# A change to a kernel

A Trainium2 kernel in raw Bass. Each change is traced through the code before it is run; then its result is given, and at the end why.

## The inputs

The reference program's inputs, by name, type and shape:

~~~text
x: float32 [64, 128, 128]
adj: float32 [64, 128, 128]
L0_gnn_w_se: float32 [3, 128]
L0_gnn_b_se: float32 [3]
L0_gnn_conv1_w: float32 [128, 128, 1]
L0_gnn_bn1_g: float32 [128]
L0_gnn_bn1_b: float32 [128]
L0_gnn_bn1_m: float32 [128]
L0_gnn_bn1_v: float32 [128]
L0_gnn_conv2_w: float32 [128, 128, 17]
L0_gnn_bn2_g: float32 [128]
L0_gnn_bn2_b: float32 [128]
L0_gnn_bn2_m: float32 [128]
L0_gnn_bn2_v: float32 [128]
L0_gnn_w_msg: float32 [128, 128]
L0_gnn_b_msg: float32 [128]
L0_gnn_w_ih: float32 [384, 256]
L0_gnn_b_ih: float32 [384]
L0_gnn_w_hh: float32 [384, 128]
L0_gnn_b_hh: float32 [384]
L0_ffn_gamma: float32 [128]
L0_ffn_beta: float32 [128]
L0_ffn_Wr: float32 [128, 8]
L0_ffn_br: float32 [8]
L0_ffn_W1: float32 [8, 128, 256]
L0_ffn_b1: float32 [8, 256]
L0_ffn_W2: float32 [8, 256, 128]
L0_ffn_b2: float32 [8, 128]
L1_gnn_W_q: float32 [128, 128]
L1_gnn_W_k: float32 [128, 128]
L1_gnn_W_v: float32 [128, 128]
L1_gnn_W_e: float32 [8, 1]
L1_gnn_W_o: float32 [128, 128]
L1_ffn_ln1_w: float32 [128]
L1_ffn_ln2_w: float32 [128]
L1_ffn_wq: float32 [128, 128]
L1_ffn_wk: float32 [64, 128]
L1_ffn_wv: float32 [64, 128]
L1_ffn_wo: float32 [128, 128]
L1_ffn_router_w: float32 [8, 128]
L1_ffn_w1: float32 [8, 341, 128]
L1_ffn_w2: float32 [8, 128, 341]
L1_ffn_w3: float32 [8, 341, 128]
~~~

## The kernel

This version passes the check below. Parts that the changes do not touch are left out, as marked.

~~~python
from contextlib import ExitStack
import numpy as np
import concourse.bass as bass
from concourse import mybir
F32 = mybir.dt.float32
F32R = mybir.dt.float32r
BF16 = mybir.dt.bfloat16
ALU = mybir.AluOpType
ACT = mybir.ActivationFunctionType
AX = mybir.AxisListType
B, N, D = 64, 128, 128
GB = 4
NG = B // GB
W = GB * N
# ... lines 15 to 22 left out
COLS = ["bn1_g", "bn1_b", "bn1_m", "bn1_v", "bn2_g", "bn2_b", "bn2_m", "bn2_v",
        "bi_r", "bi_z", "bi_n", "bh_r", "bh_z", "bh_n", "gamma", "beta", "ln1", "ln2"]
COL = {n: i for i, n in enumerate(COLS)}
NCOL = len(COLS) + 2 * E
# ... lines 27 to 33 stand in the diff
    step(NG - 1, 1)
def rise(g, k, per):
    return g * per + (k + 1)
def reached(g, k, per):
# ... lines 38 to 49 stand in the diff
    return t.matmul(out, w_lo, x_hi, start=False, stop=stop)
def f(ap):
    return ap.bitcast(F32)
def four(ap):
    return ap.rearrange("p (b n) -> p b n", b=GB)
def along(ap, shape):
    return ap.unsqueeze(ap.ndim).to_broadcast(shape)
def layer_norm_stats(v, sg, x_sb, g, stats, mv):
    for b in range(GB):
        i = v.bn_stats(stats[:, b, 0:6], x_sb[:, bass.ds(GB * g + b, 1), :].rearrange("p a d -> p (a d)"))
    i.then_inc(sg["stats"], 1)
    m0, q0, m1, q1, msum, mdif, qsum = (stats[:, :, k] for k in (1, 2, 4, 5, 6, 7, 8))
    v.wait_ge(sg["stats"], g + 1)
# ... lines 63 to 67 left out
    v.tensor_scalar(mv[:, 0, :], msum, 0.5, None, ALU.mult).then_inc(sg["squared"], 1)
    v.wait_ge(sg["squared"], g + 1)
    v.scalar_tensor_tensor(mv[:, 1, :], qsum, 1.0 / D, mdif, ALU.mult, ALU.add).then_inc(sg["mean_var"], 1)
# ... lines 71 to 75 left out
def layer0_gnn(nc, io, x_sb, c):
    with ExitStack() as ctx:
        def sb(name, shape, dt=F32):
            return ctx.enter_context(nc.sbuf_tensor("g0_" + name, shape, dt))
        bank = [ctx.enter_context(nc.psum_tensor(f"g0_bank{i}", [128, W], F32)) for i in range(8)]
        p_back, p_conv, p_s, p_adjT, p_msg, p_r, p_z, p_hn = bank
        p_front, p_dist = p_s, p_s
# ... lines 83 to 95 left out
        stats, mv = sb("stats", [128, GB, 9]), sb("mv", [128, 2, GB])
        rstd = sb("rstd", [128, GB])
        xn = sb("xn", [128, GB, D])
        xc = sb("xc", [128, 2, W])
        xcb = sb("xcb", [128, 2, W])
        xc_hi, xc_lo = sb("xc_hi", [128, W], F32R), sb("xc_lo", [128, W], F32R)
# ... lines 102 to 104 left out
        s3, s3sq = sb("s3", [3, W]), sb("s3sq", [3, W])
        ex, am = sb("ex", [128, W]), sb("am", [128, W])
        msg_pre, msg = sb("msg_pre", [128, W]), sb("msg", [128, W])
        cv = sb("cv", [128, W])
        cv_hi, cv_lo = sb("cv_hi", [128, W], F32R), sb("cv_lo", [128, W], F32R)
        nmp_hi, nmp_lo = sb("nmp_hi", [128, W], F32R), sb("nmp_lo", [128, W], F32R)
        tr, tz = sb("tr", [128, W]), sb("tz", [128, W])
        hn, pre_n, nn = sb("hn", [128, W]), sb("pre_n", [128, W]), sb("nn", [128, W])
        dx, upd = sb("dx", [128, W]), sb("upd", [128, W])
# ... lines 114 to 120 stand in the diff
        def _(q):
            q.dma_start(small_raw[:, :], io["small0"]).then_inc(sg["weights"], 16)
            q.dma_start(w_msg[:, :], io["w_msg"]).then_inc(sg["weights"], 16)
            q.dma_start(b_msg[:, :], io["b_msg"]).then_inc(sg["weights"], 16)
# ... lines 125 to 138 left out
        def _(t):
            def transpose_in(g):
                t.wait_ge(sg["xn"], g + 1)
                if has(g - 1):
                    t.wait_ge(sg["ex"], g)
                for b in range(GB):
                    i = t.transpose(p_front[:, bass.ts(b, N)], xn[:, b, :], c["ident"][:, :])
                i.then_inc(sg["xT"], 1)
# ... lines 147 to 155 left out
            def step(g, par):
                t.wait_ge(sg["xc_hi"], g + 1)
                t.wait_ge(sg["xc_lo"], g + 1)
                if has(g - 1):
                    t.wait_ge(sg["cv"], g)
                mm3(t, p_conv[:, :], *w(0), xc_hi[:, :], xc_lo[:, :]).then_inc(sg["conv1"], 1)
                t.matmul(p_s[0:3, :], w_se[:, :], xc[:, par, :], start=True, stop=True).then_inc(sg["s_out"], 1)
# ... lines 163 to 181 left out
                mm3(t, p_hn[:, :], *w(9), xc_hi[:, :], xc_lo[:, :]).then_inc(sg["gates_x"], 1)
# ... lines 183 to 222 left out
        def _(a):
            def evacuate_in(g, par):
                a.wait_ge(sg["xT"], g + 1)
                if has(g - 2):
                    a.wait_ge(sg["zx"], g - 1)
                if has(g - 2):
                    a.wait_ge(sg["dx"], g - 1)
                a.activation(xc[:, par, :], p_front[:, :], ACT.Copy).then_inc(sg["xc"], 1)
                if has(g - 1):
                    a.wait_ge(sg["gates_x"], g)
                a.activation(xc_hi[:, :], p_front[:, :], ACT.Copy).then_inc(sg["xc_hi"], 1)
# ... lines 234 to 279 left out
        def _(v):
            def split_in(g, par):
                v.wait_ge(sg["xc"], g + 1)
                v.wait_ge(sg["xc_hi"], g + 1)
                if has(g - 1):
                    v.wait_ge(sg["gates_x"], g)
                v.tensor_tensor(xc_lo[:, :], xc[:, par, :], f(xc_hi[:, :]), ALU.subtract).then_inc(sg["xc_lo"], 1)
# ... lines 287 to 289 left out
            def front_norm(g):
                v.wait_ge(sg["mean_var"], g + 1)
                v.wait_ge(sg["rstd"], g + 1)
                if has(g - 1):
                    v.wait_ge(sg["xT"], g)
                normalise(v, x_sb, g, mv, rstd, xn).then_inc(sg["xn"], 1)
# ... lines 296 to 312 left out
            def add_back(g):
                v.wait_ge(sg["upT"], g + 1)
                xg = x_sb[:, bass.ds(GB * g, GB), :]
                v.tensor_tensor(xg, xg, four(p_back[:, :]), ALU.add).then_inc(sg["added"], 1)
# ... lines 317 to 356 left out
            v.tensor_tensor(bn1_scale, c["col"]("bn1_g"), tmp[:, 0:1], ALU.mult).then_inc(sg["prep_vec"], 1)
            v.tensor_tensor(bn2_scale, c["col"]("bn2_g"), tmp[:, 1:2], ALU.mult).then_inc(sg["prep_vec"], 1)
            v.wait_ge(sg["prep_vec"], 3)
            v.tensor_tensor(bn1_shift, c["col"]("bn1_m"), bn1_scale, ALU.mult)
            v.tensor_tensor(bn2_shift, c["col"]("bn2_m"), bn2_scale, ALU.mult).then_inc(sg["prep_vec"], 1)
            v.wait_ge(sg["prep_vec"], 4)
            v.tensor_tensor(bn1_shift, c["col"]("bn1_b"), bn1_shift, ALU.subtract)
            v.tensor_tensor(bn2_shift, c["col"]("bn2_b"), bn2_shift, ALU.subtract).then_inc(sg["prep_vec"], 1)
            v.tensor_tensor(half_br, c["col"]("bi_r"), c["col"]("bh_r"), ALU.add)
            v.tensor_tensor(half_bz, c["col"]("bi_z"), c["col"]("bh_z"), ALU.add).then_inc(sg["prep_vec"], 1)
            v.tensor_scalar(half_bhn, c["col"]("bh_n"), 0.5, None, ALU.mult).then_inc(sg["prep_vec"], 1)
# ... lines 368 to 383 left out
        def _(p):
            def front(g):
                p.wait_ge(sg["mean_var"], g + 1)
                p.tensor_tensor(rstd[:, :], mv[:, 1, :], c["ln_eps"][:, 0:GB], ALU.add).then_inc(sg["var_eps"], 1)
                p.wait_ge(sg["var_eps"], g + 1)
                p.tensor_tensor(rstd[:, :], rstd[:, :], c["minus_half"][:, 0:GB], ALU.pow).then_inc(sg["rstd"], 1)
            def shifted(g, par):
                p.wait_ge(sg["xc"], g + 1)
                if has(g - 2):
                    p.wait_ge(sg["cv"], g - 1)
                p.tensor_tensor(xcb[:, par, :], xc[:, par, :], bn2_shift.to_broadcast([128, W]), ALU.add).then_inc(sg["xcb"], 1)
            def gru_diff(g, par):
# ... lines 396 to 398 left out
                p.tensor_tensor(dx[:, :], xc[:, par, :], nn[:, :], ALU.subtract).then_inc(sg["dx"], 1)
# ... lines 400 to 405 left out
            p.tensor_scalar(tmp[:, 0:1], c["col"]("bn1_v"), LN_EPS, None, ALU.add)
            p.tensor_scalar(tmp[:, 1:2], c["col"]("bn2_v"), LN_EPS, None, ALU.add).then_inc(sg["prep_pool"], 1)
# ... lines 408 to 414 left out
def ranks(v, sem, g, base, per, logits, gt, eq, rank, tri):
# ... lines 416 to 418 left out
    v.tensor_tensor(eq, other, mine, ALU.is_equal).then_inc(sem, 1)
    v.wait_ge(sem, rise(g, base, per))
    v.tensor_tensor(eq, eq, tri, ALU.mult).then_inc(sem, 1)
    v.wait_ge(sem, rise(g, base + 1, per))
    v.tensor_tensor(gt, gt, eq, ALU.add).then_inc(sem, 1)
    v.wait_ge(sem, rise(g, base + 2, per))
    v.tensor_reduce(rank, gt, AX.X, ALU.add).then_inc(sem, 1)
def layer0_ffn(nc, io, x_sb, c):
    with ExitStack() as ctx:
        def sb(name, shape, dt=F32):
            return ctx.enter_context(nc.sbuf_tensor("f0_" + name, shape, dt))
        bank = [ctx.enter_context(nc.psum_tensor(f"f0_bank{i}", [128, W], F32)) for i in range(8)]
        p_h, p_wb, p_y, p_front, p_back = bank[0:2], bank[2:4], bank[4:6], bank[6], bank[7]
# ... lines 432 to 441 left out
        stats, mv, rstd = sb("stats", [128, GB, 9]), sb("mv", [128, 2, GB]), sb("rstd", [128, 4, GB])
        xn = sb("xn", [128, GB, D])
        xc = sb("xc", [128, W])
        xc_hi, xc_lo = sb("xc_hi", [128, 2, W], F32R), sb("xc_lo", [128, 2, W], F32R)
# ... lines 446 to 451 left out
        wT = sb("wT", [2 * E, 2, W], F32R)
        h, hw = sb("h", [128, 2, W]), sb("hw", [128, 4, W])
        h_hi, h_lo = sb("h_hi", [128, RING, W], F32R), sb("h_lo", [128, RING, W], F32R)
# ... lines 455 to 461 stand in the diff
        @block.sync
        def _(q):
            for dst, src in ((w1_raw, io["w1_0"]), (w2_raw, io["w2_0"]), (b2_raw, io["b2_0"]), (pick_raw, io["pick_0"]),
                             (w_route, io["w_route0"]), (b_route, io["b_route0"]), (tri, io["tri"])):
                q.dma_start(dst[:, :], src).then_inc(sg["weights"], 16)
            q.wait_ge(sg["weights"], 16 * 7)
        @block.tensor
        def _(t):
            def transpose_in(g):
                t.wait_ge(sg["xn"], g + 1)
                if has(g - 1):
                    t.wait_ge(sg["wT"], g)
                for b in range(GB):
                    i = t.transpose(p_front[:, bass.ts(b, N)], xn[:, b, :], c["ident"][:, :])
                i.then_inc(sg["xT"], 1)
            def route(g):
                t.wait_ge(sg["xc"], g + 1)
                t.wait_ge(sg["xc_hi"], g + 1)
# ... lines 480 to 507 left out
            def step(g, par):
                for k in range(C):
                    if k == 0:
                        t.wait_ge(sg["xc_hi"], g + 1)
                        t.wait_ge(sg["xc_lo"], g + 1)
# ... lines 513 to 515 left out
                    mm3(t, p_h[k % 2][:, :], w1_hi[:, bass.ts(k, 128)], w1_lo[:, bass.ts(k, 128)],
                        xc_hi[:, par, :], xc_lo[:, par, :]).then_inc(sg["h_out"], 1)
# ... lines 518 to 545 left out
        def _(a):
            def evacuate_in(g, par):
                a.wait_ge(sg["xT"], g + 1)
                if has(g - 1):
                    a.wait_ge(sg["logits_out"], g)
                a.activation(xc[:, :], p_front[:, :], ACT.Identity, bias=c["col"]("beta"), scale=c["col"]("gamma")).then_inc(sg["xc"], 1)
                if reached(g, -C - 1, C):
                    a.wait_ge(sg["h_out"], rise(g, -C - 1, C))
                a.activation(xc_hi[:, par, :], p_front[:, :], ACT.Identity, bias=c["col"]("beta"),
                             scale=c["col"]("gamma")).then_inc(sg["xc_hi"], 1)
# ... lines 556 to 600 left out
        def _(v):
            def front_norm(g):
                v.wait_ge(sg["rstd_step"], rise(g, RSTD - 1, RSTD))
                if has(g - 1):
                    v.wait_ge(sg["xT"], g)
                normalise(v, x_sb, g, mv, rstd[:, 3, :], xn).then_inc(sg["xn"], 1)
            def split_in(g, par):
                v.wait_ge(sg["xc"], g + 1)
                v.wait_ge(sg["xc_hi"], g + 1)
                v.tensor_tensor(xc_lo[:, par, :], xc[:, :], f(xc_hi[:, par, :]), ALU.subtract).then_inc(sg["xc_lo"], 1)
# ... lines 611 to 641 left out
            def add_back(g):
                v.wait_ge(sg["yT"], g + 1)
                xg = x_sb[:, bass.ds(GB * g, GB), :]
                v.tensor_tensor(xg, xg, four(p_back[:, :]), ALU.add).then_inc(sg["added"], 1)
# ... lines 646 to 671 left out
            v.tensor_copy(b2_hi[:, :], b2_raw[:, :]).then_inc(sg["hi"], 1)
            v.wait_ge(sg["hi"], 1)
            v.tensor_tensor(w1_lo[:, :], w1_raw[:, :], f(w1_hi[:, :]), ALU.subtract).then_inc(sg["split"], 1)
            v.tensor_tensor(w2_lo[:, :], w2_raw[:, :], f(w2_hi[:, :]), ALU.subtract).then_inc(sg["split"], 1)
            v.tensor_tensor(b2_lo[:, :], b2_raw[:, :], f(b2_hi[:, :]), ALU.subtract).then_inc(sg["split"], 1)
# ... lines 677 to 685 left out
        def _(p):
            def front(g):
                double_norm_scale(p, sg, g, mv, rstd, c, RSTD, c["ln_eps"])
            def remainder(g, k):
# ... lines 690 to 692 left out
                p.tensor_tensor(h_lo[:, k % RING, :], hw[:, k % 4, :], f(h_hi[:, k % RING, :]),
                                ALU.subtract).then_inc(sg["h_lo"], 1)
# ... lines 695 to 701 left out
def double_norm_scale(p, sg, g, mv, rstd, c, per, eps2):
# ... lines 703 to 706 left out
    tt(rstd[:, 0, :], mv[:, 1, :], c["ln_eps"][:, 0:GB], ALU.add).then_inc(step, 1)
# ... lines 708 to 712 left out
    tt(rstd[:, 1, :], rstd[:, 1, :], mv[:, 1, :], ALU.mult).then_inc(step, 1)
# ... lines 714 to 719 left out
def attention(nc, io, x_sb, x2_sb, c):
    rope = x2_sb is not None
    pre = "a1_" if rope else "a0_"
    H = 4 if rope else 8
    HD = D // H
    HALVES = H // 4
    U = GB * HALVES
    T_LAG, PV_LAG = (1, 2) if rope else (2, 3)
    with ExitStack() as ctx:
        def sb(name, shape, dt=F32):
            return ctx.enter_context(nc.sbuf_tensor(pre + name, shape, dt))
        bank = [ctx.enter_context(nc.psum_tensor(f"{pre}bank{i}", [128, W], F32)) for i in range(8)]
        p_s, p_t, p_o, p_front, p_x = bank[0:2], bank[2:4], bank[4:6], bank[6], bank[7]
        NPROJ = 4 if rope else 2
        VH = 2 if rope else 8
        proj_raw = sb("proj_raw", [128, NPROJ * D])
        proj_hi, proj_lo = sb("proj_hi", [128, NPROJ * D], F32R), sb("proj_lo", [128, NPROJ * D], F32R)
        w_v, w_o = sb("w_v", [128, VH * HD]), sb("w_o", [128, D])
# ... lines 738 to 749 stand in the diff
        inv = sb("inv", [128, 2, 2 * H])
        yn, yT = sb("yn", [128, GB, D]), sb("yT", [128, W])
        if rope:
            cos, sin = sb("cos", [128, N]), sb("sin", [128, N])
            causal_raw, causal = sb("causal_raw", [128, N]), sb("causal", [128, N], BF16)
            rot_a, rot_b, rot = sb("rot_a", [128, 2, W]), sb("rot_b", [128, 2, W]), sb("rot", [128, 2, W])
        else:
            w_edge = sb("w_edge", [128, H])
            adj = sb("adj", [128, 2, GB, N])
            masked = sb("masked", [128, 2, GB, N], BF16)
            edge, scores = sb("edge", [128, 2, W]), sb("scores", [128, 2, W])
# ... lines 761 to 767 stand in the diff
        loads += [(cos, io["cos"]), (sin, io["sin"]), (causal_raw, io["causal"])] if rope else [(w_edge, io["w_edge"])]
# ... lines 769 to 779 stand in the diff
            if rope and reached(g, u, U):
# ... lines 781 to 787 stand in the diff
                s.dma_start(dst[:, :], src).then_inc(sg["weights"], 16)
            def load(g, par):
                if not rope:
# ... lines 791 to 796 left out
            def blocks(g, par):
                s.wait_ge(sg["k_hi"], g + 1)
                s.wait_ge(sg["k_lo"], g + 1)
                if reached(g, -U - 1, U):
# ... lines 801 to 810 stand in the diff
                        s.wait_ge(sg["input"], rise(g, 15, 16))
                    load(g + 1, 1 - par)
                    blocks(g + 1, 1 - par)
            s.wait_ge(sg["zeroed"], 2)
# ... lines 815 to 817 left out
        @block.tensor
        def _(t):
            def transpose_in(g):
                t.wait_ge(sg["xn"], g + 1)
                if has(g - 1):
                    t.wait_ge(sg["v"], g)
# ... lines 824 to 830 stand in the diff
                elif not rope:
                    t.wait_ge(sg["q_lo"], g + 1)
                elif n == 1:
# ... lines 834 to 837 left out
                elif n == 2:
                    t.wait_ge(sg["proj_a"], rise(g, 0, 2))
                else:
# ... lines 841 to 855 stand in the diff
                b, half = divmod(u, HALVES)
                out = p_s[u % 2][:, :]
                if u == 0:
                    t.wait_ge(sg["q_hi"], g + 1)
                    t.wait_ge(sg["q_lo"], g + 1)
                    t.wait_ge(sg["kb"], rise(g, KB - 1, KB))
                    if not rope:
                        t.wait_ge(sg["masked"], g + 1)
                if reached(g, u - 2, U):
                    t.wait_ge(sg["exp"] if rope else sg["scores"], rise(g, u - 2, U))
# ... lines 866 to 873 stand in the diff
                for h in range(4):
                    i = t.transpose(p_t[u % 2][:, bass.ts(h, N)], probs[:, u % 2, bass.ts(h, N)], c["ident"][:, :])
                i.then_inc(sg["pT_out"], 1)
# ... lines 877 to 889 left out
            def turn_y(g):
# ... lines 891 to 895 left out
                for b in range(GB):
                    i = t.transpose(p_x[:, bass.ts(b, N)], yn[:, b, :], c["ident"][:, :])
                i.then_inc(sg["yT_out"], 1)
            def out_product(g):
                t.wait_ge(sg["yT"], g + 1)
# ... lines 901 to 913 stand in the diff
                    if u >= T_LAG:
                        turn(g, u - T_LAG)
                    elif has(g - 1):
                        turn(g - 1, u - T_LAG + U)
                    if u >= PV_LAG:
                        weigh(g, par, u - PV_LAG)
                    elif has(g - 1):
                        weigh(g - 1, 1 - par, u - PV_LAG + U)
                    for side, n in PE_PLAN[u]:
# ... lines 923 to 933 stand in the diff
                    turn(NG - 1, U - T_LAG + j)
                weigh(NG - 1, 1, U - PV_LAG + j)
            turn_y(NG - 1)
# ... lines 937 to 950 stand in the diff
                if rope:
                    a.wait_ge(sg["rot"], rise(g, 0, 2))
                    a.activation(q_hi[:, par, :], rot[:, 0, :], ACT.Copy).then_inc(sg["q_hi"], 1)
                else:
                    a.wait_ge(sg["proj"], rise(g, 0, 2))
                    a.activation(q_hi[:, par, :], p_front[:, :], ACT.Copy, scale=SCALE).then_inc(sg["q_hi"], 1)
            def k_head(g):
                if has(g - 1):
# ... lines 959 to 968 stand in the diff
                    a.wait_ge(sg["pv"], rise(g, -U - 1, U))
                a.activation(v_ones[:, par, :, :, 0:HD],
                             p_front[:, 0:GB * VH * HD].rearrange("p (b h d) -> p b h d", b=GB, h=VH),
                             ACT.Copy).then_inc(sg["v"], 1)
            def exponent(g, u):
# ... lines 974 to 976 left out
                src = p_s[u % 2][:, :] if rope else scores[:, u % 2, :]
# ... lines 978 to 981 left out
            def evacuate_turned(g, u):
# ... lines 983 to 985 left out
                a.activation(probsT[:, u % 2, :], p_t[u % 2][:, :], ACT.Copy).then_inc(sg["pT_a"], 1)
            def y_in(g):
# ... lines 988 to 990 left out
                a.activation(yT[:, :], p_x[:, :], ACT.Copy).then_inc(sg["yT"], 1)
            def step(g, par):
                for u in range(U):
                    exponent(g, u)
                    if on_act(u - T_LAG):
                        if u >= T_LAG:
# ... lines 997 to 1017 stand in the diff
                    evacuate_turned(NG - 1, u)
            y_in(NG - 1)
        @block.vector
        def _(v):
            def front_norm(g):
                v.wait_ge(sg["rstd_step"], rise(g, RSTD - 1, RSTD))
                if has(g - 1):
                    v.wait_ge(sg["xT"], g)
                if rope:
                    normalise(v, x_sb, g, mv, rstd[:, 0, :], x2_sb[:, bass.ds(GB * g, GB), :]).then_inc(sg["base"], 1)
                normalise(v, x_sb, g, mv, rstd[:, 3 if rope else 0, :], xn).then_inc(sg["xn"], 1)
            def front_q(g, par):
                if rope:
                    rotate(g, 0)
                else:
                    v.wait_ge(sg["q_hi"], g + 1)
                    v.scalar_tensor_tensor(q_lo[:, par, :], p_front[:, :], SCALE, f(q_hi[:, par, :]), ALU.mult,
                                           ALU.subtract).then_inc(sg["q_lo"], 1)
            def front_k(g):
                if rope:
# ... lines 1038 to 1044 stand in the diff
                    v.wait_ge(sg["rot"], rise(g - 1, 1, 2))
                scale = 1.0 if n else SCALE
                v.scalar_tensor_tensor(four(rot_a[:, n, :]), four(p_front[:, :]), scale,
                                       cos[:, :].unsqueeze(1).to_broadcast([128, GB, N]), ALU.mult, ALU.mult).then_inc(sg["proj_a"], 1)
                v.wait_ge(sg["proj"], rise(g, 2 * n + 1, 4))
                v.scalar_tensor_tensor(four(rot_b[:, n, :]), four(p_x[:, :]), scale,
                                       sin[:, :].unsqueeze(1).to_broadcast([128, GB, N]), ALU.mult, ALU.mult).then_inc(sg["proj_b"], 1)
            def mask(g, par):
                v.wait_ge(sg["input"], rise(g, 15, 16))
                if reached(g, -U - 1, U):
                    v.wait_ge(sg["s_out"], rise(g, -U - 1, U))
                v.tensor_scalar(masked[:, par, :, :], adj[:, par, :, :], 0.0, NEG, ALU.is_equal,
                                ALU.mult).then_inc(sg["masked"], 1)
            def unit(g, u):
                v.wait_ge(sg["s_out"], rise(g, u, U))
                if reached(g, u - 2, U):
                    v.wait_ge(sg["exp"], rise(g, u - 2, U))
                src = p_s[u % 2]
                if not rope:
# ... lines 1064 to 1066 left out
                    src = scores[:, u % 2, :]
                v.tensor_reduce(top[:, u % 2, :], four(src[:, :]), AX.X, ALU.max, negate=True).then_inc(sg["top"], 1)
# ... lines 1069 to 1073 left out
            def divide(g):
# ... lines 1075 to 1086 left out
            def add_back(g):
                v.wait_ge(sg["o_out"], g + 1)
                xg = (x2_sb if rope else x_sb)[:, bass.ds(GB * g, GB), :]
                if rope:
                    v.wait_ge(sg["base"], g + 1)
                v.tensor_tensor(xg, xg, four(p_x[:, :]), ALU.add).then_inc(sg["added"], 1)
            def step(g, par):
                for u in range(U):
                    unit(g, u)
                    if not on_act(u - T_LAG):
                        if u >= T_LAG:
# ... lines 1098 to 1125 stand in the diff
            v.tensor_copy(ident_bf[:, :], c["ident"][:, :])
            v.tensor_copy(proj_hi[:, :], proj_raw[:, :]).then_inc(sg["hi"], 1)
            v.wait_ge(sg["hi"], 1)
            v.tensor_tensor(proj_lo[:, :], proj_raw[:, :], f(proj_hi[:, :]), ALU.subtract).then_inc(sg["split"], 1)
            layer_norm_stats(v, sg, x_sb, 0, stats, mv)
            front_norm(0)
            if not rope:
# ... lines 1133 to 1138 stand in the diff
                    evacuate_turned(NG - 1, u)
            divide(NG - 1)
            add_back(NG - 1)
        @block.gpsimd
        def _(p):
            def scales(g):
                if rope:
                    double_norm_scale(p, sg, g, mv, rstd, c, RSTD, c["rms_eps"])
                else:
                    p.wait_ge(sg["mean_var"], g + 1)
# ... lines 1149 to 1158 stand in the diff
                    p.wait_ge(sg["input"], rise(g, 15, 16))
                if reached(g, u - 2, U):
                    p.wait_ge(sg["scores"], rise(g, u - 2, U))
                p.tensor_tensor(four(edge[:, u % 2, :]), adj[:, par, b, :].unsqueeze(1).to_broadcast([128, 4, N]),
                                w_edge[:, 4 * half:4 * half + 4].unsqueeze(2).to_broadcast([128, 4, N]),
                                ALU.mult).then_inc(sg["edge"], 1)
            def rotated(g, par, n):
                p.wait_ge(sg["proj_b"], rise(g, n, 2))
                if has(g - 1):
                    p.wait_ge(sg["k_lo"] if n else sg["q_lo"], g)
                if n:
                    if has(g - 1):
                        p.wait_ge(sg["k_hi"], g)
                else:
# ... lines 1173 to 1179 stand in the diff
            def step(g, par):
# ... lines 1181 to 1201 stand in the diff
def layer1_attention(nc, io, x_sb, x2_sb, c):
    attention(nc, io, x_sb, x2_sb, c)
def layer1_ffn(nc, io, x_sb, x2_sb, c):
    with ExitStack() as ctx:
        def sb(name, shape, dt=F32):
            return ctx.enter_context(nc.sbuf_tensor("f1_" + name, shape, dt))
        bank = [ctx.enter_context(nc.psum_tensor(f"f1_bank{i}", [128, W], F32)) for i in range(8)]
        p_gate, p_up, p_wb, p_y, p_front = bank[0:2], bank[2:4], bank[4:6], bank[6], bank[7]
# ... lines 1210 to 1218 left out
        stats, mv, rstd = sb("stats", [128, GB, 9]), sb("mv", [128, 2, GB]), sb("rstd", [128, GB])
        xn, xc = sb("xn", [128, GB, D]), sb("xc", [128, W])
        xc_hi, xc_lo = sb("xc_hi", [128, 2, W], F32R), sb("xc_lo", [128, 2, W], F32R)
# ... lines 1222 to 1230 left out
        sg = {n: ctx.enter_context(nc.semaphore("f1_" + n)) for n in """small raw0 raw1 hi split stats pairs squared mean_var rstd_step xn xT xc xc_hi
            xc_lo logits_out logits route shifted ex w_head w_cat wT_out wT gate up wb act gated h h_hi h_lo y_out y yT
            result stored residual""".split()}
        block = ctx.enter_context(nc.Block())
        ROUTE = 11
        @block.sync
        def _(q):
            q.dma_start(w_route[:, :], io["w_route1"]).then_inc(sg["small"], 16)
            q.dma_start(tri[:, :], io["tri"]).then_inc(sg["small"], 16)
            for n in range(8):
                src = (io["w1_1"], io["w3_1"], io["w2_1"], io["pick_1"])[n // 2]
                if n >= 2:
                    q.wait_ge(sg["split"], n - 1)
                q.dma_start(raw[0:src.shape[0], n % 2, :], src[:, bass.ts(n % 2, HALF)]).then_inc(
                    (sg["raw0"], sg["raw1"])[n % 2], 16)
            def step(g, par):
# ... lines 1247 to 1249 left out
                q.dma_start(io["out"][bass.ds(GB * g, GB), :, :].rearrange("b n d -> n b d"),
                            four(result[:, par, :])).then_inc(sg["stored"], 16)
            over_groups(q, step)
            q.wait_ge(sg["stored"], 16 * NG)
        @block.tensor
        def _(t):
            def transpose_in(g):
                t.wait_ge(sg["xn"], g + 1)
                if has(g - 1):
                    t.wait_ge(sg["wT"], g)
                if has(g - 2):
                    t.wait_ge(sg["result"], g - 1)
                for b in range(GB):
                    i = t.transpose(p_front[:, bass.ts(b, N)], xn[:, b, :], c["ident"][:, :])
                i.then_inc(sg["xT"], 1)
            def route(g):
                t.wait_ge(sg["xc"], g + 1)
                t.wait_ge(sg["xc_hi"], g + 1)
# ... lines 1268 to 1333 left out
        def _(a):
            def evacuate_in(g, par):
                a.wait_ge(sg["xT"], g + 1)
                if has(g - 1):
                    a.wait_ge(sg["logits_out"], g)
                a.activation(xc[:, :], p_front[:, :], ACT.Copy, scale=c["col"]("ln2")).then_inc(sg["xc"], 1)
                if reached(g, -NT - 1, NT):
                    a.wait_ge(sg["up"], rise(g, -NT - 1, NT))
                a.activation(xc_hi[:, par, :], p_front[:, :], ACT.Copy, scale=c["col"]("ln2")).then_inc(sg["xc_hi"], 1)
# ... lines 1343 to 1388 left out
        def _(v):
            def front_norm(g):
                v.wait_ge(sg["rstd_step"], rise(g, 3, 4))
                if has(g - 1):
                    v.wait_ge(sg["xT"], g)
                for b in range(GB):
                    i = v.tensor_scalar(xn[:, b, :], x2_sb[:, bass.ds(GB * g + b, 1), :].rearrange("p a d -> p (a d)"),
                                        rstd[:, b:b + 1], None, ALU.mult)
                i.then_inc(sg["xn"], 1)
# ... lines 1398 to 1401 left out
            def split_in(g, par):
                v.wait_ge(sg["xc"], g + 1)
                v.wait_ge(sg["xc_hi"], g + 1)
                v.tensor_tensor(xc_lo[:, par, :], xc[:, :], f(xc_hi[:, par, :]), ALU.subtract).then_inc(sg["xc_lo"], 1)
# ... lines 1406 to 1469 left out
            for n in range(6):
                hi, lo = ((w1_hi, w1_lo), (w3_hi, w3_lo), (w2_hi, w2_lo))[n // 2]
                cols = bass.ts(n % 2, HALF)
                v.wait_ge((sg["raw0"], sg["raw1"])[n % 2], 16 * (n // 2 + 1))
                v.tensor_copy(hi[:, cols], raw[:, n % 2, :]).then_inc(sg["hi"], 1)
# ... lines 1475 to 1490 left out
        def _(p):
            def scales(g):
                p.wait_ge(sg["mean_var"], g + 1)
                p.tensor_tensor(rstd[:, :], mv[:, 0, :], mv[:, 0, :], ALU.mult).then_inc(sg["rstd_step"], 1)
                p.wait_ge(sg["rstd_step"], rise(g, 0, 4))
                p.tensor_tensor(rstd[:, :], rstd[:, :], mv[:, 1, :], ALU.add).then_inc(sg["rstd_step"], 1)
                p.wait_ge(sg["rstd_step"], rise(g, 1, 4))
                p.tensor_tensor(rstd[:, :], rstd[:, :], c["rms_eps"][:, 0:GB], ALU.add).then_inc(sg["rstd_step"], 1)
                p.wait_ge(sg["rstd_step"], rise(g, 2, 4))
                p.tensor_tensor(rstd[:, :], rstd[:, :], c["minus_half"][:, 0:GB], ALU.pow).then_inc(sg["rstd_step"], 1)
# ... lines 1501 to 1511 left out
def constants(nc, ctx, io):
    def sb(name, shape, dt=F32):
        return ctx.enter_context(nc.sbuf_tensor(name, shape, dt))
# ... lines 1515 to 1517 left out
    with nc.Block() as block:
        @block.sync
        def _(q):
            q.dma_start(ident[:, :], io["ident"]).then_inc(loaded, 16)
            q.dma_start(cols[:, :], io["cols"]).then_inc(loaded, 16)
            q.wait_ge(loaded, 32)
        @block.gpsimd
        def _(p):
            p.memset(minus_half[:, :], -0.5)
            p.memset(ln_eps[:, :], LN_EPS)
            p.memset(rms_eps[:, :], RMS_EPS)
    def col(name):
# ... lines 1530 to 1532 left out
def program(nc, io):
    with ExitStack() as ctx:
        x_sb = ctx.enter_context(nc.sbuf_tensor("x_sb", [128, B, D], F32))
# ... lines 1536 to 1542 left out
def laid_out(a):
    A = {k: np.asarray(v) for k, v in a.items()}
    rows = lambda m: np.ascontiguousarray(m)
# ... lines 1546 to 1567 left out
def more(A, rows):
# ... lines 1569 to 1584 left out
    return {
# ... lines 1586 to 1592 left out
        "cos": rows(np.tile(np.cos(angle), (4, 1))), "sin": rows(np.tile(np.sin(angle) * sign, (4, 1))),
# ... lines 1594 to 1599 left out
def kernel(**inputs):
# ... lines 1601 to 1607 left out
    io["out"] = nc.dram_tensor("out", (B, N, D), F32, kind="ExternalOutput").ap()
# ... lines 1609 to 1611 left out
~~~

## The check

Each version is built for the chip and then run in the instruction-level simulator with its race detector on. The run must end, and the outputs must be finite and agree with the reference within bounds. A version can fail by a data race, a semaphore race, a deadlock, NaN or inf, wrong values, a read of memory that it has not written, or a refusal by the build. The simulator fills memory that was never written with NaN and refuses most reads of bytes that still belong to an earlier tile.

## Change 1, to the kernel above

~~~diff
--- before.py
+++ after.py
@@ -27,7 +27,7 @@
 def over_groups(eng, step):
     step(0, 0)
     step(1, 1)
-    with eng.Fori(2, NG - 2, 2) as g:
+    with eng.Fori(2, NG - 3, 2) as g:
         step(g, 0)
         step(g + 1, 1)
     step(NG - 2, 0)
@@ -38,12 +38,15 @@
     return not isinstance(g, int) or g * per + k >= 0
 def has(g):
     return not isinstance(g, int) or 0 <= g < NG
-def clear(nc, sg):
-    with nc.Block() as block:
-        @block.gpsimd
-        def _(p):
-            for sem in sg.values():
-                p.sem_clear(sem)
+def clear_behind(nc, sg):
+    def leave(failed, *_):
+        if not failed:
+            with nc.Block() as block:
+                @block.gpsimd
+                def _(p):
+                    for sem in sg.values():
+                        p.sem_clear(sem)
+    return leave
 def mm3(t, out, w_hi, w_lo, x_hi, x_lo, start=True, stop=True):
     t.matmul(out, w_hi, x_hi, start=start, stop=False)
     t.matmul(out, w_hi, x_lo, start=False, stop=False)
@@ -114,7 +117,7 @@
         sg = {n: ctx.enter_context(nc.semaphore("g0_" + n)) for n in """weights input prep_pool prep_vec split stats pairs squared mean_var var_eps rstd xn
             xT xc xc_hi xc_lo xcb conv1 h1 h1_hi h1_lo s_out s3 s3sq msg_out msg_pre msg adjT am gates_x dist ex
             conv2 cv cv_hi cv_lo nmp nmp_hi nmp_lo gates tr tz hn rn pre_n nn dx zx upd upT added""".split()}
-        ctx.callback(clear, nc, sg)
+        ctx.push(clear_behind(nc, sg))
         block = ctx.enter_context(nc.Block())
         n_weights = 6
         @block.sync
@@ -455,7 +458,7 @@
         y = sb("y", [128, W])
         sg = {n: ctx.enter_context(nc.semaphore("f0_" + n)) for n in """weights hi split stats pairs squared mean_var rstd_step xn xT xc xc_hi xc_lo
             logits_out logits route gap tanh_gap w_cat wT_out wT wb h_out h hw h_hi h_lo y_out y yT added""".split()}
-        ctx.callback(clear, nc, sg)
+        ctx.push(clear_behind(nc, sg))
         block = ctx.enter_context(nc.Block())
         RSTD = 7
         ROUTE = 10
@@ -738,12 +741,12 @@
         ident_bf = sb("ident_bf", [128, 128], BF16)
         stats, mv, rstd = sb("stats", [128, GB, 9]), sb("mv", [128, 2, GB]), sb("rstd", [128, 4, GB])
         xn = sb("xn", [128, GB, D])
-        xc = sb("xc", [128, W])
-        xc_hi, xc_lo = sb("xc_hi", [128, W], F32R), sb("xc_lo", [128, W], F32R)
+        xc = sb("xc", [128, 2, W])
+        xc_hi, xc_lo = sb("xc_hi", [128, 2, W], F32R), sb("xc_lo", [128, 2, W], F32R)
         q_hi, q_lo = sb("q_hi", [128, 2, W], F32R), sb("q_lo", [128, 2, W], F32R)
-        k_hi, k_lo = sb("k_hi", [128, W], F32R), sb("k_lo", [128, W], F32R)
-        kb_hi = sb("kb_hi", [128, 2, H, GB, N], F32R)
-        kb_lo = sb("kb_lo", [128, 2, H, GB, N], F32R)
+        k_split = sb("k_split", [128, 2, W], F32R)
+        k_hi, k_lo = k_split[:, 0, :], k_split[:, 1, :]
+        k_blocks = sb("k_blocks", [128, 2, 2, H, GB, N], F32R)
         v_ones = sb("v_ones", [128, 2, GB, VH, HD + 1])
         top = sb("top", [128, 2, 4])
         probs, probsT = sb("probs", [128, 2, W]), sb("probsT", [128, 2, W])
@@ -761,7 +764,7 @@
         sg = {n: ctx.enter_context(nc.semaphore(pre + n)) for n in """weights zeroed hi split input stats pairs squared mean_var rstd_step xn xT xc
             xc_hi xc_lo proj proj_a proj_b rot q_hi q_lo k_hi k_lo kb v_out v masked edge s_out scores top exp
             pT_out pT_v pT_a pv inv yn yT_out yT o_out added base""".split()}
-        ctx.callback(clear, nc, sg)
+        ctx.push(clear_behind(nc, sg))
         block = ctx.enter_context(nc.Block())
         loads = [(proj_raw, io["proj1"] if rope else io["proj0"]), (w_v, io["w_v1"] if rope else io["w_v0"]),
                  (w_o, io["w_o1"] if rope else io["w_o0"])]
@@ -769,11 +772,12 @@
         RSTD = 7 if rope else 2
         SCALE = float(np.float32(1.0 / np.sqrt(np.float32(HD))))
         if rope:
-            PE_PLAN = [[("front", 0)], [("front", 1), ("front", 2)], [("front", 3), ("front", 4), ("back", 0)],
-                       [("back", 1), ("front", 5)]]
+            PE_PLAN = [[("front", 0), ("front", 1)], [("front", 2), ("front", 3)], [("front", 4), ("in", 0), ("back", 0)],
+                       [("back", 1)]]
+            NORM, SPLIT, Q_AT, K_AT, V_AT, IN_AT, Y_AT, ADD_AT = 2, 3, 0, 1, 3, 3, 2, 3
         else:
-            PE_PLAN = [[], [("front", 0)], [], [("front", 1), ("back", 0)], [("back", 1), ("front", 2)], [],
-                       [("front", 3)], []]
+            PE_PLAN = [[("front", 0)], [("front", 1)], [], [("front", 2)], [("back", 0)], [("in", 0), ("back", 1)], [], []]
+            NORM, SPLIT, Q_AT, K_AT, V_AT, IN_AT, Y_AT, ADD_AT = 4, 6, 1, 2, 4, 6, 5, 6
         def on_act(u):
             return not rope and u % 2 == 1
         def turned(eng, g, u):
@@ -781,7 +785,7 @@
                 eng.wait_ge(sg["pT_v"], rise(g, u, U))
             if not rope and reached(g, u // 2, U // 2):
                 eng.wait_ge(sg["pT_a"] if on_act(u) else sg["pT_v"], rise(g, u // 2, U // 2))
-        KB = 32 * H
+        KB = 16 * H
         @block.sync
         def _(s):
             for dst, src in loads:
@@ -801,10 +805,10 @@
                     s.wait_ge(sg["s_out"], rise(g, -U - 1, U))
                 if has(g - 1):
                     s.wait_ge(sg["kb"], rise(g - 1, KB - 1, KB))
-                for src, dst in ((k_hi, kb_hi), (k_lo, kb_lo)):
-                    for h in range(H):
-                        rows = slice(HD * h, HD * h + HD)
-                        s.dma_start(f(dst[rows, par, h, :, :]), four(f(src[rows, :]))).then_inc(sg["kb"], 16)
+                for h in range(H):
+                    rows = slice(HD * h, HD * h + HD)
+                    s.dma_start(f(k_blocks[rows, par, :, h, :, :]),
+                                f(k_split[rows, :, :]).rearrange("p s (b n) -> p s b n", b=GB)).then_inc(sg["kb"], 16)
             def step(g, par):
                 if has(g + 1):
                     if not rope:
@@ -824,7 +828,7 @@
                 for b in range(GB):
                     i = t.transpose(p_front[:, bass.ts(b, N)], xn[:, b, :], c["ident"][:, :])
                 i.then_inc(sg["xT"], 1)
-            def project(g, n):
+            def project(g, par, n):
                 if n == 0:
                     t.wait_ge(sg["xc_hi"], g + 1)
                     t.wait_ge(sg["xc_lo"], g + 1)
@@ -841,15 +845,15 @@
                     t.wait_ge(sg["proj_b"], rise(g, 0, 2))
                 out = p_x if rope and n % 2 else p_front
                 mm3(t, out[:, :], proj_hi[:, bass.ts(n, D)], proj_lo[:, bass.ts(n, D)],
-                    xc_hi[:, :], xc_lo[:, :]).then_inc(sg["proj"], 1)
-            def values(g):
+                    xc_hi[:, par, :], xc_lo[:, par, :]).then_inc(sg["proj"], 1)
+            def values(g, par):
                 if rope:
                     t.wait_ge(sg["proj_a"], rise(g, 1, 2))
                 else:
                     t.wait_ge(sg["k_lo"], g + 1)
                 width = VH * HD
                 for b in range(GB):
-                    i = t.matmul(p_front[:, b * width:(b + 1) * width], xc[:, bass.ts(b, N)], w_v[:, :],
+                    i = t.matmul(p_front[:, b * width:(b + 1) * width], xc[:, par, bass.ts(b, N)], w_v[:, :],
                                  start=True, stop=True)
                 i.then_inc(sg["v_out"], 1)
             def score(g, par, u):
@@ -866,8 +870,8 @@
                 mask = causal[:, :] if rope else masked[:, par, b, :]
                 t.matmul(four(out), ident_bf[:, :], mask.unsqueeze(1).to_broadcast([128, 4, N]), start=True, stop=False)
                 heads, nodes = slice(4 * half, 4 * half + 4), bass.ts(b, N)
-                mm3(t, four(out), q_hi[:, par, nodes], q_lo[:, par, nodes], kb_hi[:, par, heads, b, :],
-                    kb_lo[:, par, heads, b, :], start=False).then_inc(sg["s_out"], 1)
+                mm3(t, four(out), q_hi[:, par, nodes], q_lo[:, par, nodes], k_blocks[:, par, 0, heads, b, :],
+                    k_blocks[:, par, 1, heads, b, :], start=False).then_inc(sg["s_out"], 1)
             def turn(g, u):
                 t.wait_ge(sg["exp"], rise(g, u, U))
                 turned(t, g, u - 2)
@@ -901,13 +905,11 @@
                 for b in range(GB):
                     i = t.matmul(p_x[:, bass.ts(b, N)], yT[:, bass.ts(b, N)], w_o[:, :], start=True, stop=True)
                 i.then_inc(sg["o_out"], 1)
-            def front(g, n):
-                if n == 0:
-                    transpose_in(g)
-                elif n <= NPROJ:
-                    project(g, n - 1)
+            def front(g, par, n):
+                if n < NPROJ:
+                    project(g, par, n)
                 else:
-                    values(g)
+                    values(g, par)
             def step(g, par):
                 for u in range(U):
                     score(g, par, u)
@@ -923,11 +925,15 @@
                         if side == "back" and has(g - 1):
                             (turn_y, out_product)[n](g - 1)
                         if side == "front" and has(g + 1):
-                            front(g + 1, n)
+                            front(g + 1, 1 - par, n)
+                        if side == "in" and has(g + 2):
+                            transpose_in(g + 2)
             t.wait_ge(sg["weights"], 16 * len(loads))
             t.wait_ge(sg["split"], 1)
-            for n in range(NPROJ + 2):
-                front(0, n)
+            transpose_in(0)
+            for n in range(NPROJ + 1):
+                front(0, 0, n)
+            transpose_in(1)
             over_groups(t, step)
             for j in range(PV_LAG):
                 if j < T_LAG:
@@ -937,14 +943,14 @@
             out_product(NG - 1)
         @block.scalar
         def _(a):
-            def evacuate_in(g):
+            def evacuate_in(g, par):
                 a.wait_ge(sg["xT"], g + 1)
                 if rope:
-                    a.activation(xc[:, :], p_front[:, :], ACT.Copy, scale=c["col"]("ln1")).then_inc(sg["xc"], 1)
-                    a.activation(xc_hi[:, :], p_front[:, :], ACT.Copy, scale=c["col"]("ln1")).then_inc(sg["xc_hi"], 1)
+                    a.activation(xc[:, par, :], p_front[:, :], ACT.Copy, scale=c["col"]("ln1")).then_inc(sg["xc"], 1)
+                    a.activation(xc_hi[:, par, :], p_front[:, :], ACT.Copy, scale=c["col"]("ln1")).then_inc(sg["xc_hi"], 1)
                 else:
-                    a.activation(xc[:, :], p_front[:, :], ACT.Copy).then_inc(sg["xc"], 1)
-                    a.activation(xc_hi[:, :], p_front[:, :], ACT.Copy).then_inc(sg["xc_hi"], 1)
+                    a.activation(xc[:, par, :], p_front[:, :], ACT.Copy).then_inc(sg["xc"], 1)
+                    a.activation(xc_hi[:, par, :], p_front[:, :], ACT.Copy).then_inc(sg["xc_hi"], 1)
             def q_head(g, par):
                 if reached(g, -U - 1, U):
                     a.wait_ge(sg["s_out"], rise(g, -U - 1, U))
@@ -959,10 +965,10 @@
                     a.wait_ge(sg["kb"], rise(g - 1, KB - 1, KB))
                 if rope:
                     a.wait_ge(sg["rot"], rise(g, 1, 2))
-                    a.activation(k_hi[:, :], rot[:, 1, :], ACT.Copy).then_inc(sg["k_hi"], 1)
+                    a.activation(k_hi, rot[:, 1, :], ACT.Copy).then_inc(sg["k_hi"], 1)
                 else:
                     a.wait_ge(sg["proj"], rise(g, 1, 2))
-                    a.activation(k_hi[:, :], p_front[:, :], ACT.Copy).then_inc(sg["k_hi"], 1)
+                    a.activation(k_hi, p_front[:, :], ACT.Copy).then_inc(sg["k_hi"], 1)
             def values(g, par):
                 a.wait_ge(sg["v_out"], g + 1)
                 if reached(g, -U - 1, U):
@@ -997,21 +1003,22 @@
                             evacuate_turned(g, u - T_LAG)
                         elif has(g - 1):
                             evacuate_turned(g - 1, u - T_LAG + U)
-                    if has(g - 1) and u == (2 if rope else 3):
+                    if has(g + 1):
+                        if u == Q_AT + rope:
+                            q_head(g + 1, 1 - par)
+                        if u == K_AT + rope:
+                            k_head(g + 1)
+                        if u == V_AT:
+                            values(g + 1, 1 - par)
+                    if has(g + 2) and u == IN_AT:
+                        evacuate_in(g + 2, par)
+                    if has(g - 1) and u == Y_AT:
                         y_in(g - 1)
-                    if has(g + 1):
-                        if u == (0 if rope else 1):
-                            evacuate_in(g + 1)
-                        if u == (2 if rope else 3):
-                            q_head(g + 1, 1 - par)
-                        if u == (3 if rope else 4):
-                            k_head(g + 1)
-                        if u == (3 if rope else 6):
-                            values(g + 1, 1 - par)
-            evacuate_in(0)
+            evacuate_in(0, 0)
             q_head(0, 0)
             k_head(0)
             values(0, 0)
+            evacuate_in(1, 1)
             over_groups(a, step)
             for u in range(U - T_LAG, U):
                 if on_act(u):
@@ -1038,7 +1045,7 @@
                     rotate(g, 1)
                 else:
                     v.wait_ge(sg["k_hi"], g + 1)
-                    v.tensor_tensor(k_lo[:, :], p_front[:, :], f(k_hi[:, :]), ALU.subtract).then_inc(sg["k_lo"], 1)
+                    v.tensor_tensor(k_lo, p_front[:, :], f(k_hi), ALU.subtract).then_inc(sg["k_lo"], 1)
             def rotate(g, n):
                 v.wait_ge(sg["proj"], rise(g, 2 * n, 4))
                 if has(g - 1):
@@ -1098,28 +1105,24 @@
                             evacuate_turned(g, u - T_LAG)
                         elif has(g - 1):
                             evacuate_turned(g - 1, u - T_LAG + U)
-                    if has(g + 1) and u == 0:
-                        layer_norm_stats(v, sg, x_sb, g + 1, stats, mv)
-                        front_norm(g + 1)
-                    if has(g + 1) and not rope:
-                        if u == 2:
+                    if has(g + 1):
+                        if u == Q_AT:
+                            front_q(g + 1, 1 - par)
+                        if u == K_AT:
+                            front_k(g + 1)
+                        if u == 3 and not rope:
                             mask(g + 1, 1 - par)
-                        if u == 3:
-                            front_q(g + 1, 1 - par)
-                        if u == 4:
-                            front_k(g + 1)
-                    if has(g + 1) and rope:
-                        if u == 1:
-                            front_q(g + 1, 1 - par)
-                        if u == 2:
-                            front_k(g + 1)
-                    if has(g - 1):
-                        if u == PV_LAG - 1:
-                            divide(g - 1)
-                        if u == (3 if rope else 5):
-                            add_back(g - 1)
+                    if has(g - 1) and u == PV_LAG - 1:
+                        divide(g - 1)
+                    if has(g + 2):
+                        if u == 0:
+                            layer_norm_stats(v, sg, x_sb, g + 2, stats, mv)
+                        if u == NORM:
+                            front_norm(g + 2)
+                    if has(g - 1) and u == ADD_AT:
+                        add_back(g - 1)
             v.memset(v_ones[:, :, :, :, HD:HD + 1], 1.0)
-            v.memset(f(kb_hi[:, :, :, :, :]), 0.0).then_inc(sg["zeroed"], 1)
+            v.memset(f(k_blocks[:, 0, :, :, :, :]), 0.0).then_inc(sg["zeroed"], 1)
             v.wait_ge(sg["weights"], 16 * len(loads))
             if rope:
                 v.tensor_copy(causal[:, :], causal_raw[:, :])
@@ -1133,6 +1136,8 @@
                 mask(0, 0)
             front_q(0, 0)
             front_k(0)
+            layer_norm_stats(v, sg, x_sb, 1, stats, mv)
+            front_norm(1)
             over_groups(v, step)
             for u in range(U - T_LAG, U):
                 if not on_act(u):
@@ -1149,10 +1154,10 @@
                     p.tensor_tensor(rstd[:, 0, :], mv[:, 1, :], c["ln_eps"][:, 0:GB], ALU.add).then_inc(sg["rstd_step"], 1)
                     p.wait_ge(sg["rstd_step"], rise(g, 0, RSTD))
                     p.tensor_tensor(rstd[:, 0, :], rstd[:, 0, :], c["minus_half"][:, 0:GB], ALU.pow).then_inc(sg["rstd_step"], 1)
-            def split_in(g):
+            def split_in(g, par):
                 p.wait_ge(sg["xc"], g + 1)
                 p.wait_ge(sg["xc_hi"], g + 1)
-                p.tensor_tensor(xc_lo[:, :], xc[:, :], f(xc_hi[:, :]), ALU.subtract).then_inc(sg["xc_lo"], 1)
+                p.tensor_tensor(xc_lo[:, par, :], xc[:, par, :], f(xc_hi[:, par, :]), ALU.subtract).then_inc(sg["xc_lo"], 1)
             def edge_bias(g, par, u):
                 b, half = divmod(u, HALVES)
                 if u == 0:
@@ -1173,7 +1178,7 @@
                     if has(g - 1):
                         p.wait_ge(sg["q_hi"], g)
                 p.tensor_tensor(rot[:, n, :], rot_a[:, n, :], rot_b[:, n, :], ALU.add).then_inc(sg["rot"], 1)
-                hi, lo, s_hi, s_lo = ((k_hi[:, :], k_lo[:, :], sg["k_hi"], sg["k_lo"]) if n else
+                hi, lo, s_hi, s_lo = ((k_hi, k_lo, sg["k_hi"], sg["k_lo"]) if n else
                                       (q_hi[:, par, :], q_lo[:, par, :], sg["q_hi"], sg["q_lo"]))
                 p.wait_ge(s_hi, g + 1)
                 p.tensor_tensor(lo, rot[:, n, :], f(hi), ALU.subtract).then_inc(s_lo, 1)
@@ -1181,21 +1186,23 @@
                 for u in range(U):
                     if not rope:
                         edge_bias(g, par, u)
-                    if has(g + 1):
+                    if rope and has(g + 1) and u in (Q_AT, K_AT):
+                        rotated(g + 1, 1 - par, int(u == K_AT))
+                    if has(g + 2):
                         if u == 0:
-                            scales(g + 1)
-                        if u == 1:
-                            split_in(g + 1)
-                        if rope and u >= 2:
-                            rotated(g + 1, 1 - par, u - 2)
-            p.memset(f(kb_lo[:, :, :, :, :]), 0.0).then_inc(sg["zeroed"], 1)
+                            scales(g + 2)
+                        if u == SPLIT:
+                            split_in(g + 2, par)
+            p.memset(f(k_blocks[:, 1, :, :, :, :]), 0.0).then_inc(sg["zeroed"], 1)
             if not rope:
                 p.wait_ge(sg["weights"], 16 * len(loads))
             scales(0)
-            split_in(0)
+            split_in(0, 0)
             if rope:
                 rotated(0, 0, 0)
                 rotated(0, 0, 1)
+            scales(1)
+            split_in(1, 1)
             over_groups(p, step)
 def layer1_gnn(nc, io, x_sb, c):
     attention(nc, io, x_sb, None, c)
~~~

### Trace

1. Hunks in order.
 - `over_groups`: the Fori end goes from 14 to 13 (NG = 16).
 - `clear` becomes `clear_behind`, pushed on the ExitStack in three functions.
 - Attention buffers: `xc`, `xc_hi`, `xc_lo` gain two slots; `k_hi`/`k_lo` become views of `k_split`; `kb_hi`/`kb_lo` merge into `k_blocks`.
 - `PE_PLAN` and the placement constants are new, and `KB` goes from 32·H to 16·H.
 - Sync `blocks`: one DMA per head.
 - PE: `project`, `values`, `score`, `front` and a new "in" entry that runs `transpose_in(g + 2)`.
 - ACT, DVE and Pool: input work moves to g + 2; the memsets split `k_blocks` by parity; the prologues gain group 1.

2. Loop bounds. With an exclusive end, `Fori(2, 13, 2)` gives g = 2, 4, ..., 12, the same six trips as end 14. An inclusive end of 14 would have run groups 14 and 15 twice in the passing version. The deepest access in the loop is (12 + 1) + 2 = 15, the last group. `has(g + 2)` is false at 14 and 15. All 16 groups are prepared once: 0 and 1 in the prologue, 2 to 15 in steps 0 to 13.

3. Does `ctx.push(clear_behind(...))` call properly? A plain function has no `__exit__`, so ExitStack calls it with the exception triple. `failed` is None on a clean exit, `leave` emits the clears and returns None, and the position in the stack is unchanged.

4. `k_blocks` is [128, 2, 2, H, GB, N]. DVE zeroes parity 0 and Pool parity 1, so every byte is written, and sync waits for `zeroed` 2. Each DMA moves rows × 2 × 4 × 128 on both sides, with partitions in dim 0 only. H DMAs of 16 give 16·H per group, which equals the new `KB`. `k_head(g)` waits for `kb` of g - 1 before overwriting `k_split`, and `k_lo` follows `k_hi`. `k_blocks[:, par, 0, heads, b, :]` is [128, 4, 128], as `four(out)` needs. Space: the blocks keep 64 KiB at H = 8, and the x buffers add 6 KiB; neither attention phase is near 208 KiB.

5. Could group g + 2 overwrite an `xc` slot still in use by group g? `evacuate_in(g + 2, par)` waits for `xT` g + 3. That transpose waits for `v` at g + 2, so `values(g + 1)` and all earlier projections have finished. `xc_lo` waits for `xc` and `xc_hi`. The slot is free, and so is `p_front`.

6. `mv`, `rstd` and `xn`: stats(g + 2) follow `front_norm(g + 1)` on DVE, which waited for `rstd_step`, so Pool has read `mv`. `front_norm(g + 2)` waits for `xT` g + 2, so `xn` has been read. Pool's rewrite of `rstd` waits for `mean_var` g + 3, raised by DVE after that norm and after a self-wait on `stats`.

7. Progress with rope False (U = 8).
 - PE u = 0 projects q; ACT and DVE take it at u = 1; PE projects k at u = 1; ACT and DVE take it at u = 2; PE makes values at u = 3.
 - ACT raises `v` at u = 4, needing no score later than score 4 before it. PE transposes g + 2 at u = 5, after score 4 and score 5.
 - `xn` comes from DVE u = 4, with Pool scales from u = 0. ACT evacuates at u = 6 and Pool splits at u = 6, after edge 6. `y_in` at u = 5 follows `turn_y` at PE u = 4, and `add_back` at u = 6 follows `out_product` at PE u = 5.
 No entry waits for a later score than its own position supplies, so this instance advances.

8. Progress with rope True (U = 4, T_LAG = 1, PV_LAG = 2). The constants read NORM 2, SPLIT 3, Q_AT 0, K_AT 1, V_AT 3, IN_AT 3, Y_AT 2, ADD_AT 3. PE u = 2 runs `[("front", 4), ("in", 0), ("back", 0)]` after score 2. Front 4 is `values(g + 1)`, and "in" is `transpose_in(g + 2)`.
 Who raises the `v` that the transpose needs? The line is `t.wait_ge(sg["v"], g)` with argument g + 2. At step 0 the wait is `v` >= 2. The ACT prologue's `values(0, 0)` made it 1. The second increment is `values(1, 1)` in ACT's step 0, under `if u == V_AT`, at u = 3.

9. What stands before it on ACT? The body at u = 3 starts with `exponent(g, u)`, that is `exponent(0, 3)`, whose source is `p_s[1]`, written by score 3. Its wait lines are left out, but it consumes unit 3's scores and `top`. DVE's `unit(0, 3)` visibly starts with `v.wait_ge(sg["s_out"], rise(g, u, U))` = 4 and then raises `top`. The fourth `s_out` comes from `score(0, 1)`... this index needs correction in the next step.

10. Correction: the fourth increment is `score(0, par, 3)`, with par 0, issued at the top of PE's u = 3. PE is in order and stands at u = 2 in the transpose's wait. The cycle is: PE transpose_in(2) waits for `v` 2; ACT `values(1)` stands behind `exponent(0, 3)`; that needs `top` 4 from DVE; DVE waits for `s_out` 4; PE issues score 3 only after the transpose. The Trainium skill's TensorE page lets only LDWEIGHTS be pulled ahead while matmuls keep program order, and its PSUM page calls the ScalarE and VectorE queues strict FIFO. Nothing passes the blocked wait.

11. Does another line open the cycle? `has(g - 1)` for group 2 is true, so the wait is emitted. `v` has no other printed increment; `v_out` is a separate semaphore. In the old plan, rope values also ran at ACT u = 3, but the next transpose stood at u = 0 of the following step, after score 3. The move to u = 2 created the cycle. Had `exponent` no wait at all, it would race with score 3, which a passing version excludes.

12. Remaining rope places: from step 1 on, ACT's `y_in(g - 1)` at u = 2 also needs "back" 0, behind the same transpose. The order of `p_x` users on PE is unchanged: projections 1 and 3, `turn_y`, `out_product`. `rotated` at Pool u = 0 and 1 matches DVE's q and k at 0 and 1, with ACT one unit later.

13. Weighing: buffers, counts and the non-rope instance hold up. The rope attention should stop in its first step on every schedule, with PE, ACT and DVE waiting in a ring. No certain fault was found earlier, so a deadlock is expected as the first failure.

Verdict before the run: it deadlocks (chance of passing: 3 in 100).

### Result

The version deadlocked.

~~~text
DeadlockException: Deadlock detected!
simulate(): machine quiescent with 21 timeline(s) still parked — deadlock:
  Core 0: ACT waits for DVE, DVE waits for PE, PE waits for ACT.
  The program has branches, so an instruction said to be still to come may never run.
  Core 0: ACT is stuck at I-8998 (EventSemaphore, just before kernel.py:985): a1_top (Sem151) is 3 and must be >= 4. DVE I-9366 (TensorReduce, kernel.py:1075) would add 1, but comes 1 instruction after I-9365, where DVE is stuck; 20 more instructions would add to it.
  Core 0: DVE is stuck at I-9365 (EventSemaphore, just before kernel.py:
~~~

## Trying a fix

Steps 8 to 10 found this: the message's ACT at `a1_top` 3, needing 4, is `exponent(0, 3)`, ahead of `values(1, 1)`. The message is cut inside DVE's entry. `V_AT` 2 puts the `v` increment behind unit 2 only and leaves the new `PE_PLAN` whole.

~~~diff
--- before.py
+++ after.py
@@ -775,5 +775,5 @@
             PE_PLAN = [[("front", 0), ("front", 1)], [("front", 2), ("front", 3)], [("front", 4), ("in", 0), ("back", 0)],
                        [("back", 1)]]
-            NORM, SPLIT, Q_AT, K_AT, V_AT, IN_AT, Y_AT, ADD_AT = 2, 3, 0, 1, 3, 3, 2, 3
+            NORM, SPLIT, Q_AT, K_AT, V_AT, IN_AT, Y_AT, ADD_AT = 2, 3, 0, 1, 2, 3, 2, 3
         else:
             PE_PLAN = [[("front", 0)], [("front", 1)], [], [("front", 2)], [("back", 0)], [("in", 0), ("back", 1)], [], []]
~~~

At u = 2 ACT now passes `exponent(g, 2)`, `k_head(g + 1)` and `values(g + 1)`. Front 4 supplies `v_out` before the transpose on PE, and Pool's `rotated` supplies `rot` from its u = 1. `y_in` still follows. The wait on `pv` counts only group g - 1, weighed by u = 1. Buffers and counts are unchanged. The remaining risk is a race or ordering fault in rope code that the deadlock hid, possibly in left-out waits. Chance of passing: 87 in 100.

The patched version passed the check.

The run confirms that the ring of waits is open and that no second fault hid behind it in simulation; the patched version was not run on a chip. The patch cures the fault and changes one constant of the new plan, leaving the rest of the change as it was. On ACT, `values(g + 1)` now stands before `exponent(g, 3)`, and also before `y_in(g - 1)`, so the second wait that step 12 named is satisfied too. By the printed lines, `("in", 0)` at PE u = 3, after score 3, would also open the ring; that was not run. "counts only group g - 1" is false: 4g covers all groups through g - 1.

## Why change 1 failed

The deciding rule comes from the code: each engine's instructions stand in program order, and every wait in the ring needs an increment placed after another blocked wait. A chip would hang too.

Before the change the same `v` wait was safe because the transpose stood after all four scores of the step that raised `v`.

The trace in hindsight. The forecast of a deadlock was right, and the deciding steps 8, 10 and 11 hold. Step 9's "`score(0, 1)`" was a wrong index, which step 10 corrected.

Step 9 inferred the wait inside `exponent` from left-out lines; the result settles it as a wait on `top`. The message says that PE waits for ACT but is cut before it names the semaphore; that it is `v` is read from the code, and the passing patch, which moves only the place of `values` on ACT, bears it out. The patched version supports, in simulation, the trace's reading of the loop end, `k_blocks`, `KB` and the non-rope schedule, though no run tested these hunks alone. Step 4's claim that space is not near 208 KiB rested on a total that cannot be formed from the printed lines; the build settles that it fits.

To carry over. When a software-pipelined schedule moves a stage to an earlier unit, list the wait it carries, find where the increment stands on the other engine, and check that nothing ahead of that increment needs, directly or through a third engine, an instruction the moved stage now precedes. Do this for each variant of the plan, with the semaphore values of the first step and of a later one, since the first step skips the work guarded by `has(g - 1)`.
